# Pool-engine ordering around the selector set-up in the last image of the two-layer convolution and attention kernel

A Trainium2 kernel in raw Bass, reviewed for correctness before it was run.

## The reference

~~~python
import numpy as np
import jax
import jax.numpy as jnp
def _softmax(x, axis=-1):
    return jax.nn.softmax(x, axis=axis)
def _gelu(x):
    return jax.nn.gelu(x, approximate=True)
def _silu(x):
    return jax.nn.silu(x)
def _sigmoid(x):
    return jax.nn.sigmoid(x)
def _layernorm(x, axis=-1, eps=1e-5):
    m = jnp.mean(x, axis=axis, keepdims=True)
    v = jnp.var(x, axis=axis, keepdims=True)
    return (x - m) / jnp.sqrt(v + eps)
def _scatter_add(tgt, idx, src, axis=0):
    return tgt.at[idx].add(src)
def _segment_sum(src, seg, n):
    return jax.ops.segment_sum(src, seg, n)
kernel_name = 'mk_conv_seq_d2_conv_nchw64_685f7f'
def setup_inputs(seed: int = 0):
    np.random.seed(seed)
    _w = jnp.asarray
    def _rec_inputs():
        import jax
        import jax.numpy as jnp
        _gk = jax.random.key(seed)
        x = -0.0002023 + 1 * jax.random.normal(jax.random.fold_in(_gk, 1), (32, 64, 56, 56), jnp.float32)
        return x
    x = _rec_inputs()
    def _L0_conv_setup():
        import jax, jax.numpy as jnp
        import numpy as np
        G = 8
        CPG = 8
        C = G * CPG
        OC2 = CPG * (CPG + 1) // 2
        OC3 = CPG * (CPG + 1) * (CPG + 2) // 6
        CONV3_SCALE = 0.1
        _I2, _J2 = np.triu_indices(CPG)
        _T3 = np.array([(i, j, k) for i in range(CPG) for j in range(i, CPG) for k in range(j, CPG)], dtype=np.int32)
        _I3, _J3, _K3 = (_T3[:, 0], _T3[:, 1], _T3[:, 2])
        key = jax.random.key(seed)
        ks = jax.random.split(key, 5)
        B, H, W = (32, 56, 56)
        inp = jax.random.normal(ks[0], (B, C, H, W), dtype=jnp.float32)
        W2 = jax.random.normal(ks[1], (G, CPG, OC2), dtype=jnp.float32) * (1.0 / np.sqrt(OC2))
        b2 = jax.random.normal(ks[2], (C,), dtype=jnp.float32) * 0.01
        W3 = jax.random.normal(ks[3], (G, CPG, OC3), dtype=jnp.float32) * (1.0 / np.sqrt(OC3))
        b3 = jax.random.normal(ks[4], (C,), dtype=jnp.float32) * 0.01
        beta2 = jnp.ones((1, C, 1, 1), dtype=jnp.float32)
        beta3 = jnp.ones((1, C, 1, 1), dtype=jnp.float32)
        return {'inp': inp, 'W2': W2, 'b2': b2, 'W3': W3, 'b3': b3, 'beta2': beta2, 'beta3': beta3}
    _L0_conv_all = _L0_conv_setup()
    _L0_conv_in = {k: v for k, v in _L0_conv_all.items() if k in ('W2', 'b2', 'W3', 'b3', 'beta2', 'beta3', )}
    del _L0_conv_all
    def _L1_conv_setup():
        import jax, jax.numpy as jnp
        import numpy as np
        N, C, H, W = (8, 64, 56, 56)
        NL_C = 0.5
        EPS = 1e-05
        def _bn(x, gamma, beta, mean, var):
            inv = jax.lax.rsqrt(var + EPS)
            return (x - mean[:, None, None]) * (inv * gamma)[:, None, None] + beta[:, None, None]
        key = jax.random.key(seed)
        ks = jax.random.split(key, 11)
        l = jax.random.normal(ks[0], (N, C, H, W), jnp.float32)
        w_inside = jax.random.normal(ks[1], (C, C, 1, 1), jnp.float32) * 0.1
        gamma1 = jax.random.normal(ks[2], (C,), jnp.float32)
        beta1 = jax.random.normal(ks[3], (C,), jnp.float32)
        mean1 = jax.random.normal(ks[4], (C,), jnp.float32)
        var1 = jax.random.uniform(ks[5], (C,), jnp.float32, 0.5, 1.5)
        w_dw = jax.random.normal(ks[6], (C, 1, 3, 3), jnp.float32) * 0.1
        gamma2 = jax.random.normal(ks[7], (C,), jnp.float32)
        beta2 = jax.random.normal(ks[8], (C,), jnp.float32)
        mean2 = jax.random.normal(ks[9], (C,), jnp.float32)
        var2 = jax.random.uniform(ks[10], (C,), jnp.float32, 0.5, 1.5)
        return dict(l=l, w_inside=w_inside, gamma1=gamma1, beta1=beta1, mean1=mean1, var1=var1, w_dw=w_dw, gamma2=gamma2, beta2=beta2, mean2=mean2, var2=var2)
    _L1_conv_all = _L1_conv_setup()
    _L1_conv_in = {k: v for k, v in _L1_conv_all.items() if k in ('w_inside', 'gamma1', 'beta1', 'mean1', 'var1', 'w_dw', 'gamma2', 'beta2', 'mean2', 'var2', )}
    del _L1_conv_all
    return {
        "x": x,
        "L0_conv_W2": _L0_conv_in["W2"],
        "L0_conv_b2": _L0_conv_in["b2"],
        "L0_conv_W3": _L0_conv_in["W3"],
        "L0_conv_b3": _L0_conv_in["b3"],
        "L0_conv_beta2": _L0_conv_in["beta2"],
        "L0_conv_beta3": _L0_conv_in["beta3"],
        "L1_conv_w_inside": _L1_conv_in["w_inside"],
        "L1_conv_gamma1": _L1_conv_in["gamma1"],
        "L1_conv_beta1": _L1_conv_in["beta1"],
        "L1_conv_mean1": _L1_conv_in["mean1"],
        "L1_conv_var1": _L1_conv_in["var1"],
        "L1_conv_w_dw": _L1_conv_in["w_dw"],
        "L1_conv_gamma2": _L1_conv_in["gamma2"],
        "L1_conv_beta2": _L1_conv_in["beta2"],
        "L1_conv_mean2": _L1_conv_in["mean2"],
        "L1_conv_var2": _L1_conv_in["var2"],
    }
def reference(x, L0_conv_W2, L0_conv_b2, L0_conv_W3, L0_conv_b3, L0_conv_beta2, L0_conv_beta3, L1_conv_w_inside, L1_conv_gamma1, L1_conv_beta1, L1_conv_mean1, L1_conv_var1, L1_conv_w_dw, L1_conv_gamma2, L1_conv_beta2, L1_conv_mean2, L1_conv_var2):
    import jax
    import jax.numpy as jnp
    def _L0_conv_ref(inp, W2, b2, W3, b3, beta2, beta3):
        import jax, jax.numpy as jnp
        import numpy as np
        G = 8
        CPG = 8
        C = G * CPG
        OC2 = CPG * (CPG + 1) // 2
        OC3 = CPG * (CPG + 1) * (CPG + 2) // 6
        CONV3_SCALE = 0.1
        _I2, _J2 = np.triu_indices(CPG)
        _T3 = np.array([(i, j, k) for i in range(CPG) for j in range(i, CPG) for k in range(j, CPG)], dtype=np.int32)
        _I3, _J3, _K3 = (_T3[:, 0], _T3[:, 1], _T3[:, 2])
        B, Ch, H, Wd = inp.shape
        x = inp.reshape(B, G, CPG, H, Wd)
        p2 = x[:, :, _I2] * x[:, :, _J2]
        y2 = jnp.einsum('bgihw,goi->bgohw', p2, W2).reshape(B, Ch, H, Wd) + b2[None, :, None, None]
        p3 = x[:, :, _I3] * x[:, :, _J3] * x[:, :, _K3]
        y3 = jnp.einsum('bgihw,goi->bgohw', p3, W3).reshape(B, Ch, H, Wd) + b3[None, :, None, None]
        return inp + y2 * beta2 + y3 * beta3 * CONV3_SCALE
    def _L1_conv_ref(l, w_inside, gamma1, beta1, mean1, var1, w_dw, gamma2, beta2, mean2, var2):
        import jax, jax.numpy as jnp
        import numpy as np
        N, C, H, W = (8, 64, 56, 56)
        NL_C = 0.5
        EPS = 1e-05
        def _bn(x, gamma, beta, mean, var):
            inv = jax.lax.rsqrt(var + EPS)
            return (x - mean[:, None, None]) * (inv * gamma)[:, None, None] + beta[:, None, None]
        n, n_in, h, w = l.shape
        c_red = int(NL_C * n_in)
        g = jax.lax.conv_general_dilated(l, w_inside, (1, 1), 'VALID', dimension_numbers=('NCHW', 'OIHW', 'NCHW'))
        g = jnp.clip(_bn(g, gamma1, beta1, mean1, var1), 0.0, 6.0)
        theta = l[:, :c_red]
        f = jnp.einsum('niab,nicd->nabcd', theta, theta)
        f = jax.nn.softmax(f.reshape(n, h * w, h, w), axis=1)
        f = jax.nn.softmax(f.reshape(n, h * w, h * w), axis=2)
        f = f.reshape(n, h, w, h, w)
        out = jnp.einsum('nabcd,nicd->niab', f, g)
        out = out / h * w
        out = jax.lax.conv_general_dilated(out, w_dw, (1, 1), ((1, 1), (1, 1)), dimension_numbers=('NCHW', 'OIHW', 'NCHW'), feature_group_count=n_in)
        out = _bn(out, gamma2, beta2, mean2, var2)
        return out + l
    def _gn(v, G=32, eps=1e-5):
        B_, C_, H_, W_ = v.shape
        g = v.reshape(B_, G, C_ // G, H_, W_)
        m = jnp.mean(g, axis=(2, 3, 4), keepdims=True)
        s = jnp.var(g, axis=(2, 3, 4), keepdims=True)
        return ((g - m) / jnp.sqrt(s + eps)).reshape(v.shape)
    def _ln_c(v, eps=1e-6):
        m = jnp.mean(v, axis=1, keepdims=True)
        s = jnp.var(v, axis=1, keepdims=True)
        return (v - m) / jnp.sqrt(s + eps)
    def _ln_t(v, eps=1e-5):
        m = jnp.mean(v, axis=-1, keepdims=True)
        s = jnp.var(v, axis=-1, keepdims=True)
        return (v - m) / jnp.sqrt(s + eps)
    def _to_tokens(v):
        B_, C_, H_, W_ = v.shape
        return v.reshape(B_, C_, H_ * W_).transpose(0, 2, 1)
    def _from_tokens(t, like):
        B_, C_, H_, W_ = like.shape
        return t.transpose(0, 2, 1).reshape(B_, C_, H_, W_)
    x = _L0_conv_ref(x, L0_conv_W2, L0_conv_b2, L0_conv_W3, L0_conv_b3, L0_conv_beta2, L0_conv_beta3)
    x = _L1_conv_ref(x, L1_conv_w_inside, L1_conv_gamma1, L1_conv_beta1, L1_conv_mean1, L1_conv_var1, L1_conv_w_dw, L1_conv_gamma2, L1_conv_beta2, L1_conv_mean2, L1_conv_var2)
    return x
_drawn_inputs = setup_inputs
def setup_inputs(seed=0):
    import zlib
    import numpy as np
    out = dict(_drawn_inputs(seed))
    spreads = {'L0_conv_beta2': (1.0, 0.2), 'L0_conv_beta3': (1.0, 0.6)}
    factors = {'L0_conv_b2': 8.0,
     'L0_conv_b3': 54.061,
     'L1_conv_var1': 184.369,
     'L1_conv_w_inside': 13.028,
     'L1_conv_mean1': 8.694}
    for name, (base, spread) in spreads.items():
        noise = np.random.default_rng([zlib.crc32(name.encode()), seed]).standard_normal(out[name].shape)
        drawn = base * np.exp(spread * noise) if base else spread * noise
        out[name] = jnp.asarray(drawn.astype(out[name].dtype))
    for name, factor in factors.items():
        out[name] = (out[name] * factor).astype(out[name].dtype)
    return out
~~~

## The kernel before

This version failed with a data race:

~~~text
RaceCondition: Serialization hazard (Pool instruction with Q7 core 0 writing SBUF partitions 32-47 then Pool instruction with Q7 core 2 writing SBUF partitions 32-47): the earlier instruction is Pool instruction #1811 and engine Pool is only synchronized with Pool instructions through #1809 when the current instruction issues; two Q7 cores both reading, or both writing, the same 16 SBUF partitions at the same time can corrupt data and hang the Pool engine (seen on trn2 hardware). Make the Pool engine wait for the earlier instruction's completion before it issues the current one.
Earlier instruction:
I-7604 :  PL Memset out=[dt.float32@at_THL_set+8256:[[256, 1], [1, 64]]] mode=Const constant=1065353216  update:S[at_gcl]++1
Current instruction:
I-7608 :  PL TensorCopy wait:S[at_pef]>=1423 out=[dt.float32@at_ZP_set:[[3136, 128], [1, 1568]]] in=[dt.float32@at_ring_set:[[31360, 128], [1, 1568]]]  update:S[at_gadd]++1
~~~

Parts that the change does not touch are left out, as marked.

~~~python
from contextlib import ExitStack
import numpy as np
import concourse.bass as bass
import concourse.mybir as mybir
F32 = mybir.dt.float32
F32R = mybir.dt.float32r
ALU = mybir.AluOpType
ACT = mybir.ActivationFunctionType
AX = mybir.AxisListType
C, H, W = 64, 56, 56
HW = H * W
G, CPG = 8, 8
EPS = 1e-5
NCH = 7
NX = 4
CH = HW // NCH
EARLY = 8
NT = 25
HALF_KEYS = 24
PAIR = 2 * NT - 1
QC = 392
PIECES = ((0, 3), (3, 6), (6, 8))
NP = len(PIECES)
GROUPS = [range(a, b) for a, b in ((0, 4), (4, 8), (8, 12), (12, 16), (16, 19), (19, 22), (22, 25))]
LAST_GROUPS = GROUPS[:-1] + [range(22, 24), range(24, 25)]
BATCHES = [range(0, 7), range(7, 13), range(13, 19), range(19, 25)]
RING = 10
HALF = 1536
POOL_OF = (2, 2, 2, 2, 2, 1, 0)
POOLED = [t for g, (r, m) in enumerate(zip(GROUPS, POOL_OF)) for t in (r[:m] if g else r[1:1 + m])]
POOLED_IN = 5
LAT = 60
SHARE = 21
CENTRE_FIRST = (3, 4, 5, 0, 1, 2, 6, 7, 8)
SUM = -1
# ... lines 36 to 216 left out
def layer0(nc, ctx, memory, a, x, yd, hld, n_img):
    def sb(name, shape, dt=F32):
        return memory.enter_context(nc.sbuf_tensor("l0_" + name, shape, dt))
    def sem(name):
        return ctx.enter_context(nc.semaphore("l0_" + name))
    X2 = [sb(f"X2{i}", [128, HW]) for i in range(NX)]
    XH = [sb(f"XH{i}", [128, CH], F32R) for i in range(2)]
    XX = [sb(f"XX{i}", [128, CH], F32R) for i in range(4)]
    P2 = [sb(f"P2{i}", [128, 2, CH]) for i in range(3)]
    XB = [sb(f"XB{i}", [128, 4, CH]) for i in range(3)]
    U = [sb(f"U{i}", [128, 4, CH]) for i in range(3)]
    self_ = sb("self", [128, 3, 128])
    sel = sb("sel", [128, 3, 128], F32R)
    R = sb("R", [128, 32])
# ... lines 231 to 235 left out
    WT = sb("WT", [128, 2, 128])
# ... lines 237 to 240 left out
    YO = [sb(f"YO{i}", [128, HW]) for i in range(2)]
    TH = sb("TH", [128, HW // 4])
    HO = [sb(f"HO{i}", [128, HW // 4], F32R) for i in range(2)]
    LO = [sb(f"LO{i}", [128, HW // 4], F32R) for i in range(2)]
    SEL = memory.enter_context(nc.psum_tensor("l0_SEL", [128, 2, 2, 512], F32))
    TY = [memory.enter_context(nc.psum_tensor(f"l0_TY{i}", [128, 512], F32)) for i in range(4)]
# ... lines 247 to 262 left out
    NU = NCH * n_img
# ... lines 264 to 456 left out
def build(nc, a, out, n_img):
    x = a["x"].rearrange("n c h w -> n c (h w)")
    out = out.rearrange("n c h w -> n c (h w)")
    yd = nc.dram_tensor("yd", (n_img, C, HW), F32, kind="Internal").ap()
    hld = nc.dram_tensor("hld", (n_img, 2, 32, HW), F32, kind="Internal").ap()
# ... lines 462 to 465 left out
    with ctx:
        def sb(name, shape, dt=F32):
            return ctx.enter_context(nc.sbuf_tensor("at_" + name, shape, dt))
        def sem(name):
            return ctx.enter_context(nc.semaphore("at_" + name))
        THM = [sb(f"THM{i}", [128, HW], F32R) for i in range(2)]
        THS = sb("THS", [128, 2 * HALF], F32R)
        THL = sb("THL", [128, 2, 128], F32R)
        YT = [sb(f"YT{i}", [65, 896]) for i in range(2)]
        GT = [sb(f"GT{i}", [128, NT, C]) for i in range(2)]
        ZC = sb("ZC", [98, 32])
        MX = sb("MX", [128, 4, NP])
        NM = sb("NM", [128, 4])
        ZS = sb("ZS", [128, 4])
        RZ = sb("RZ", [128, 4])
        ones = sb("ones", [128, 3, 32])
        WG = sb("WG", [65, C])
# ... lines 483 to 491 left out
        ACC = sb("ACC", [128, 4, QC])
        ZACC = sb("ZACC", [128, 2, QC])
        OUTB = sb("OUTB", [128, HW // 2])
        CIN = sb("CIN", [128, 30, 58])
        ZB = sb("ZB", [128, 30, 56])
        ZP = sb("ZP", [128, HW])
        last = n_img - 1
        OUTL = GT[1 - last % 2][:, :, :].rearrange("p t c -> p (t c)")[:, 0:HW // 2]
        CINL = ZP[:, 0:30 * 58].rearrange("p (r w) -> p r w", w=58)
        spread = THL[:, :, :].bitcast(F32).rearrange("p i (k c) -> p (i k) c", c=64)
        PS = ctx.enter_context(nc.psum_tensor("at_S", [128, 2, 3, 512], F32))
        AV = [ctx.enter_context(nc.psum_tensor(f"at_AV{i}", [128, 512], F32)) for i in range(2)]
        att = nc.dram_tensor("att", (2, C, HW), F32, kind="Internal").ap()
        zd = nc.dram_tensor("zd", (2, HW), F32, kind="Internal").ap()
        rzd = nc.dram_tensor("rzd", (2, HW), F32, kind="Internal").ap()
        s_c = sem("c")
        s_thm = [sem(f"thm{i}") for i in range(2)]
        s_ths = [sem(f"ths{i}") for i in range(2)]
        s_thl = sem("thl")
        s_yt = [sem(f"yt{i}") for i in range(2)]
        s_acc = sem("acc")
        s_zc = sem("zc")
        s_rz = sem("rz")
        s_ep = sem("ep")
        s_out = sem("out")
        g_ms = sem("gms")
        g_w = sem("gw")
        g_done = sem("gdone")
        g_cl = sem("gcl")
        g_fin = sem("gfin")
        s_ol = sem("ol")
        s_halo = sem("halo")
        v_rl = sem("vrl")
        v_ol = sem("vol")
        v_sc = sem("vsc")
        v_bd = sem("vbd")
        pe_b = sem("peb")
        g_add = sem("gadd")
        a_sq = sem("asq")
        v_w = sem("vw")
        v_wt = sem("vwt")
        v_ms = sem("vms")
        v_nm = sem("vnm")
        v_fin = sem("vfin")
        v_m = sem("vm")
        v_r = sem("vr")
        v_ev = sem("vev")
        v_rc = sem("vrc")
        pe_s = sem("pes")
        pe_f = sem("pef")
        a_p1 = sem("ap1")
        a_p2 = sem("ap2")
        block = ctx.enter_context(nc.Block())
        def added(n, t, h):
            return 2 * (len(POOLED) * n + POOLED.index(t)) + h + 1
        def ready_at(n):
            return ended[index["o" if n == last else "z", n, len(groups(n, n_img)) - 1, 3 if n == last else 1]]
        def yt_of(k):
            if k in (2, 3):
                return THM[1][0:65, 896 * (k - 2):896 * (k - 1)].bitcast(F32)
            return YT[k % 2][:, :]
        @block.sync
        def _(e):
            def thm(n):
                if n >= 2:
                    e.wait_ge(pe_s, NP * (base(n - 2) + NT))
                elif n == 1:
                    e.wait_ge(pe_f, index["g", 0, 3, 0] + 1)
                for blk in range(4):
                    e.dma_start(THM[n % 2][32 * blk:32 * blk + 32, :].bitcast(F32), hld[n, blk % 2]).then_inc(s_thm[n % 2], 16)
            def ths(n, h):
                lo, hi = (0, HALF) if h == 0 else (HALF, 2 * HALF)
                if n >= 1:
                    e.wait_ge(pe_s, NP * (base(n - 1) + (n - 1) % 2 + (12 if h == 0 else 24)))
                for blk in range(4):
                    e.dma_start(THS[32 * blk:32 * blk + 32, lo:hi].bitcast(F32), hld[n, blk // 2, :, lo:hi])\
                     .then_inc(s_ths[h], 16)
            def thl(n):
                if n >= 2:
                    e.wait_ge(pe_s, NP * (PAIR * (n // 2 - 1) + NT))
                i = n % 2
                for blk in range(4):
                    e.dma_start(THL[32 * blk:32 * blk + 32, i, 64 * i:64 * i + 64].bitcast(F32),
                                hld[n, blk // 2, :, 2 * HALF:]).then_inc(s_thl, 16)
            def yt(n, b):
                k = 4 * n + b
                if k >= 4:
                    k_ = k - 2 if k >= 6 else k - 4
                    e.wait_ge(pe_f, index["g", k_ // 4, k_ % 4, 0] + 1)
                r = BATCHES[b]
                lo, hi = 128 * r[0], min(128 * (r[-1] + 1), HW)
                e.dma_start(yt_of(k)[0:64, 0:hi - lo], yd[n, :, lo:hi]).then_inc(s_yt[k % 2], 16)
            def acc_out(n, kind, i):
                e.wait_ge(v_ev, index[kind, n, len(GROUPS) - 1, i] + 1)
                if kind == "o":
                    for h in range(2):
                        q = 4 * h + i
                        e.dma_start(att[n % 2, :, QC * q:QC * q + QC], ACC[64 * h:64 * h + 64, i, :])\
                         .then_inc(s_acc, 16)
                else:
                    for j in range(4):
                        q = 4 * i + j
                        e.dma_start(zd[n % 2, QC * q:QC * q + QC].rearrange("(o q) -> o q", o=1),
                                    ZACC[32 * j:32 * j + 1, i, :]).then_inc(s_acc, 16)
            def z_in(n):
                e.wait_ge(s_acc, 256 * (n + 1))
                e.dma_start(ZC[:, :], zd[n % 2].rearrange("(p f) -> p f", f=32)).then_inc(s_zc, 16)
            def z_out(n):
                if n == 0:
                    e.wait_ge(g_ms, 9)
                else:
                    e.wait_ge(g_done, n)
                    e.wait_ge(s_out, 32 * n)
                halves = [(slice(64 * h, 64 * h + 64), *((0, 29, 1) if h == 0 else (27, 56, 0)), h) for h in range(2)]
                for p, r0, r1, d0, h in halves:
                    e.dma_start(CIN[p, d0:d0 + 29, 1:57],
                                att[n % 2, :, W * r0:W * r1].rearrange("c (r w) -> c r w", w=W)).then_inc(s_ep, 16)
                    e.dma_start(OUTB[p, :], yd[n, :, HW // 2 * h:HW // 2 * (h + 1)]).then_inc(s_ep, 16)
                e.wait_ge(v_rc, n + 1)
                e.dma_start(rzd[n % 2].rearrange("(p f) -> p f", f=32), ZC[:, :]).then_inc(s_rz, 16)
                e.wait_ge(s_rz, 16 * (n + 1))
                for p, r0, r1, d0, h in halves:
                    e.dma_start(ZB[p, d0:d0 + 29, :].rearrange("p r w -> p (r w)"),
                                rzd[n % 2, W * r0:W * r1].partition_broadcast(64)).then_inc(s_ep, 16)
            def store(n):
                e.wait_ge(g_done, n + 1)
                for h in range(2):
                    e.dma_start(out[n, :, HW // 2 * h:HW // 2 * (h + 1)], OUTB[64 * h:64 * h + 64, :])\
                     .then_inc(s_out, 16)
            def last_in():
                if last:
                    e.wait_ge(pe_f, index["o", last - 1, len(GROUPS) - 1, 3] + 1)
                for h in range(2):
                    e.dma_start(OUTL[64 * h:64 * h + 64, :], yd[last, :, HW // 2 * h:HW // 2 * (h + 1)]).then_inc(s_ol, 16)
            def last_out():
                e.wait_ge(v_bd, 3)
                e.wait_ge(v_sc, 2)
                e.dma_start(CINL[64:128, 0, 1:57], CINL[0:64, 28, 1:57]).then_inc(s_halo, 16)
                e.dma_start(CINL[0:64, 29, 1:57], CINL[64:128, 1, 1:57]).then_inc(s_halo, 16)
                for done, r0, r1 in ((v_fin, 0, SHARE), (g_fin, SHARE, 28)):
                    e.wait_ge(done, 1)
                    for h in range(2):
                        e.dma_start(out[last, :, HW // 2 * h + W * r0:HW // 2 * h + W * r1],
                                    OUTL[64 * h:64 * h + 64, W * r0:W * r1]).then_inc(s_out, 16)
            todo = []
            for n in range(n_img):
                f = base(n)
                if n >= 1:
                    todo.append((f - NT + 1.2, thm, (n,)))
                    todo.append((f - NT + 14, ths, (n, 0)))
                    todo.append((f + 1.1, ths, (n, 1)))
                    for b in range(4):
                        todo.append((ended[index["g", n, b, 0]] - 5 + 0.01 * b, yt, (n, b)))
                if n >= 2:
                    todo.append((f - NT + 15, thl, (n,)))
                r = ready_at(n)
                if n == last:
                    todo.append((r + 15, last_out, ()))
                    continue
                for kind, m in (("o", 4), ("z", 2)):
                    for i in range(m):
                        todo.append((ended[index[kind, n, len(GROUPS) - 1, i]] + 1, acc_out, (n, kind, i)))
                todo.append((r + 1.5, z_in, (n,)))
                todo.append((r + 4, z_out, (n,)))
                todo.append((ready_at(n + 1) + 3.9 if n + 1 < last else r + 24, store, (n,)))
                if n + 1 == last:
                    todo.append((r + 8, last_in, ()))
            def early():
                e.wait_ge(g_ms, 7)
                thm(0)
                for h in range(2):
                    ths(0, h)
                for n in range(min(2, n_img)):
                    thl(n)
                e.wait_ge(v_ms, 3)
                for b in range(4):
                    yt(0, b)
            l0_sync(e, early)
            for _, f, args in sorted(todo, key=lambda v: v[0]):
                f(*args)
            e.wait_ge(s_out, 32 * n_img + 32)
        @block.gpsimd
        def _(e):
            e.memset(ones[:, 0, :], 1.0).then_inc(g_ms, 1)
            e.memset(ones[:, 1:3, :], 0.0).then_inc(g_ms, 1)
            e.wait_ge(g_ms, 2)
            for i in range(2):
                used, rest = (slice(64 * i, 64 * i + 64), slice(64 - 64 * i, 128 - 64 * i))
                e.memset(ones[used, 1 + i, :], 1.0).then_inc(g_ms, 1)
                e.memset(GT[i][rest, HALF_KEYS, :], 0.0).then_inc(g_ms, 1)
                e.wait_ge(g_ms, 4 + 2 * i)
            e.memset(THL[:, :, :].bitcast(F32), 0.0).then_inc(g_ms, 1)
            l0_gpsimd(e)
            l0_stored(e)
            e.memset(CIN[:, :, :], 0.0).then_inc(g_ms, 1)
            e.memset(ZB[:, :, :], 0.0).then_inc(g_ms, 1)
            k = [0]
            def link(ins):
                ins.then_inc(g_w, 1)
                k[0] += 1
                e.wait_ge(g_w, k[0])
            O3 = OUTB[:, :].rearrange("p (r w) -> p r w", w=W)
            T3 = ZB[:, 1:29, :]
            def add(n, t, h):
                s = base(n) + t
                v = ring[:, s % RING, HW // 2 * h:HW // 2 * (h + 1)]
                z = ZP[:, HW // 2 * h:HW // 2 * (h + 1)]
                e.wait_ge(a_p2, s + 1)
                if n == last and t == POOLED[0] and h == 0:
                    if n:
                        e.wait_ge(pe_s, NP * (base(n - 1) + NT))
                    e.memset(spread[:, :, :], 0.0).then_inc(g_cl, 1)
                    e.wait_ge(g_cl, 1)
                    for j in range(4):
                        e.memset(spread[32 * j:32 * j + 1, j, :], 1.0).then_inc(g_cl, 1)
                if t == POOLED[0]:
                    if n:
                        e.wait_ge(pe_f, index["z", n - 1, POOLED_IN, h] + 1)
                    e.tensor_copy(z, v).then_inc(g_add, 1)
                else:
                    e.wait_ge(g_add, added(n, t, h) - 2)
                    e.tensor_tensor(z, z, v, ALU.add).then_inc(g_add, 1)
            def convolve(n, step):
                v, part = divmod(step - 2, 2)
                i, j = divmod(v, 3)
                if step == 0:
                    e.wait_ge(s_ep, 96 * (n + 1))
                    link(e.tensor_tensor(CIN[:, :, 1:57], CIN[:, :, 1:57], ZB[:, :, :], ALU.mult))
                elif step == 1:
                    link(e.tensor_scalar(OUTB[:, :], OUTB[:, :], 1.0, bq[:, 4:5], ALU.mult, ALU.add))
                elif part == 0:
                    link(e.tensor_scalar(T3, CIN[:, i:i + 28, j:j + 56], w9[:, v:v + 1], 0.0, ALU.mult, ALU.add))
                elif v < 8:
                    link(e.tensor_tensor(O3, O3, T3, ALU.add))
                else:
                    e.tensor_tensor(O3, O3, T3, ALU.add).then_inc(g_done, 1)
            def last_rows():
                O3 = OUTL.rearrange("p (r w) -> p r w", w=W)[:, SHARE:28, :]
                T3 = ZB[:, 0:28 - SHARE, :]
                e.wait_ge(v_ol, 1)
                e.wait_ge(v_bd, 3)
                e.wait_ge(v_sc, 4)
                for k_, v in enumerate(CENTRE_FIRST):
                    i, j = divmod(v, 3)
                    if k_ == 3:
                        e.wait_ge(s_halo, 32)
                    link(e.tensor_scalar(T3, CINL[:, SHARE + i:28 + i, j:j + 56], w9[:, v:v + 1], 0.0, ALU.mult, ALU.add))
                    ins = e.tensor_tensor(O3, O3, T3, ALU.add)
                    if k_ < 8:
                        link(ins)
                ins.then_inc(g_fin, 1)
            e.wait_ge(v_wt, 1)
            for what, n, i in pool_order:
                if what == "add":
                    add(*n, i)
                else:
                    convolve(n, i)
            last_rows()
        @block.scalar
        def _(e):
            for dst, src in ((bn1[:, 0:4, :].rearrange("p a c -> p (a c)"), a["bn1"].partition_broadcast(65)),
                             (bn1[0:64, 4, :], a["wg"]), (bn2[:, 0:4], a["bn2"]), (w9[:, :], a["w9"])):
                e.dma_start(dst, src).then_inc(s_c, 16)
            e.wait_ge(v_w, 2)
            e.activation(bn1[:, 3, :], bn1[:, 3, :], ACT.Sqrt).then_inc(a_sq, 1)
            e.activation(bn2[:, 3:4], bn2[:, 3:4], ACT.Sqrt).then_inc(a_sq, 1)
            l0_scalar(e)
            def first(s):
                i = s % 4
                e.wait_ge(v_nm, s + 1)
                if s >= 4:
                    e.wait_ge(v_r, s - 3)
                v = ring[:, s % RING, :]
                e.activation(v, v, ACT.Exp, bias=NM[:, i:i + 1], accum_out=ZS[:, i:i + 1]).then_inc(a_p1, 1)
            def second(s):
                i = s % 4
                e.wait_ge(v_r, s + 1)
                v = ring[:, s % RING, :]
                e.activation(v, v, ACT.Exp, scale=RZ[:, i:i + 1]).then_inc(a_p2, 1)
            for s in range(total + 1):
                if s < total:
                    first(s)
                if s >= 1:
                    second(s - 1)
        @block.vector
        def _(e):
            k = [0]
            def link(ins):
                ins.then_inc(v_w, 1)
                k[0] += 1
                e.wait_ge(v_w, k[0])
            for i in range(2):
                e.memset(YT[i][64:65, :], 1.0).then_inc(v_ms, 1)
            e.memset(THM[1][64:65, 0:2 * 896].bitcast(F32), 1.0).then_inc(v_ms, 1)
            e.wait_ge(s_c, 16 * 4)
            link(e.tensor_scalar(bn1[:, 3, :], bn1[:, 3, :], EPS, None, ALU.add))
            link(e.tensor_scalar(bn2[:, 3:4], bn2[:, 3:4], EPS, None, ALU.add))
            e.wait_ge(a_sq, 2)
            link(e.reciprocal(bn1[:, 3, :], bn1[:, 3, :]))
            link(e.tensor_tensor(bn1[:, 0, :], bn1[:, 0, :], bn1[:, 3, :], ALU.mult))
            link(e.tensor_tensor(bn1[:, 2, :], bn1[:, 2, :], bn1[:, 0, :], ALU.mult))
            link(e.tensor_tensor(WG[0:64, :], bn1[0:64, 4, :], bn1[0:64, 0, :], ALU.mult))
            link(e.tensor_tensor(WG[64:65, :], bn1[64:65, 1, :], bn1[64:65, 2, :], ALU.subtract))
            link(e.reciprocal(bq[:, 0:1], bn2[:, 3:4]))
            link(e.tensor_tensor(bq[:, 1:2], bn2[:, 0:1], bq[:, 0:1], ALU.mult))
            link(e.tensor_tensor(bq[:, 2:3], bn2[:, 2:3], bq[:, 1:2], ALU.mult))
            link(e.tensor_tensor(bq[:, 4:5], bn2[:, 1:2], bq[:, 2:3], ALU.subtract))
            e.tensor_scalar(w9[:, :], w9[:, :], bq[:, 1:2], float(W) / float(H), ALU.mult, ALU.mult)\
             .then_inc(v_wt, 1)
            l0_vector(e)
            def piece(k):
                s, c = divmod(k, NP)
                i = s % 4
                a_, b = PIECES[c]
                e.wait_ge(pe_s, k + 1)
                if s >= RING and c == 0:
                    for m, u in tiles_of(s - RING):
                        e.wait_ge(pe_f, index["z", m, group_of(m, u, n_img), 1] + 1)
                        if u in POOLED:
                            e.wait_ge(g_add, added(m, u, 1))
                if s >= 4 and c == 0:
                    e.wait_ge(v_nm, s - 3)
                e.tensor_scalar(ring[:, s % RING, QC * a_:QC * b].rearrange("p (b w) -> p b w", w=QC),
                                PS[:, k % 2, 0:b - a_, 0:QC], 1.0, None, ALU.mult, ALU.max,
                                accum_out=MX[:, i, c:c + 1]).then_inc(v_m, 1)
            def negmax(s):
                i = s % 4
                e.wait_ge(v_m, NP * (s + 1))
                if s >= 4:
                    e.wait_ge(a_p1, s - 3)
                e.tensor_reduce(NM[:, i:i + 1], MX[:, i, :], axis=AX.X, op=ALU.max, negate=True)\
                 .then_inc(v_nm, 1)
            def recip(s):
                i = s % 4
                e.wait_ge(a_p1, s + 1)
                if s >= 4:
                    e.wait_ge(a_p2, s - 3)
                e.reciprocal(RZ[:, i:i + 1], ZS[:, i:i + 1]).then_inc(v_r, 1)
            def shares(n):
                e.wait_ge(s_zc, 16 * (n + 1))
                e.reciprocal(ZC[:, :], ZC[:, :]).then_inc(v_rc, 1)
            def last_recip(i):
                e.wait_ge(v_ev, index["z", last, len(groups(last, n_img)) - 1, i] + 1)
                e.reciprocal(ZACC[:, i, :], ZACC[:, i, :]).then_inc(v_rl, 1)
            def last_rows():
                O3 = OUTL.rearrange("p (r w) -> p r w", w=W)[:, 0:SHARE, :]
                e.wait_ge(s_ol, 32)
                e.wait_ge(pe_f, index["z", last, POOLED_IN, 1] + 1)
                e.tensor_scalar(OUTL, OUTL, bq[:, 4:5], None, ALU.add).then_inc(v_ol, 1)
                for r in (CINL[:, 0, :], CINL[:, 29, :], CINL[:, 1:29, 0:58:57]):
                    e.memset(r, 0.0).then_inc(v_bd, 1)
                for k_ in (0, 3, 1, 2):
                    e.wait_ge(pe_b, k_ + 1)
                    if k_ == 0:
                        e.wait_ge(v_ev, len(fills))
                    e.tensor_tensor(CINL[:, 1 + 7 * k_:8 + 7 * k_, 1:57], ACC[:, k_, :].rearrange("p (r w) -> p r w", w=W),
                                    PS[:, k_ // 3, k_ % 3, 0:QC].rearrange("p (r w) -> p r w", w=W), ALU.mult)\
                     .then_inc(v_sc, 1)
                e.wait_ge(v_bd, 3)
                e.wait_ge(v_sc, 4)
                e.wait_ge(v_ol, 1)
                for k_, v in enumerate(CENTRE_FIRST):
                    i, j = divmod(v, 3)
                    if k_ == 3:
                        e.wait_ge(s_halo, 32)
                    ins = e.scalar_tensor_tensor(out=O3, in0=CINL[:, i:i + SHARE, j:j + 56], scalar=w9[:, v:v + 1],
                                                 in1=O3, op0=ALU.mult, op1=ALU.add)
                    if k_ < 8:
                        link(ins)
                ins.then_inc(v_fin, 1)
            def evacuate(f):
                fl, src = fills[f], AV[f % 2]
                e.wait_ge(pe_f, f + 1)
                if fl.kind == "g":
                    r = BATCHES[fl.i]
                    full = [t for t in r if t != HALF_KEYS]
                    h = 64 * (fl.n % 2)
                    spans = [(slice(0, 128), full[0], len(full))] + [(slice(h, h + 64), HALF_KEYS, 1)] * (HALF_KEYS in r)
                    for p, t0, m in spans:
                        o = t0 - r[0]
                        v = src[p, 64 * o:64 * (o + m)].rearrange("p (t c) -> p t c", c=64)
                        ins = e.tensor_scalar(GT[fl.n % 2][p, t0:t0 + m, :], v, 0.0, 6.0, ALU.max, ALU.min)
                elif fl.kind == "o":
                    v = ACC[:, fl.j, :]
                    if fl.i == 0:
                        if fl.n >= 1:
                            e.wait_ge(s_acc, 256 * fl.n)
                        else:
                            l0_stored(e)
                        ins = e.tensor_copy(v, src[:, 0:QC])
                    else:
                        ins = e.tensor_tensor(v, src[:, 0:QC], v, ALU.add)
                else:
                    v = ZACC[:, fl.j, :]
                    if fl.i == 0:
                        if fl.n >= 1:
                            e.wait_ge(s_acc, 256 * fl.n)
                        else:
                            l0_stored(e)
                        ins = e.tensor_copy(v, src[:, 0:QC])
                    else:
                        ins = e.tensor_tensor(v, src[:, 0:QC], v, ALU.add)
                ins.then_inc(v_ev, 1)
            acts = {"M": piece, "nm": negmax, "r": recip, "ev": evacuate}
            for n in range(last):
                late = dve_order.index(("ev", index["z", n, len(GROUPS) - 1, 1])) + 14
                dve_order.insert(late, ("rc", n))
            for i in range(2):
                end = dve_order.index(("ev", index["z", last, len(groups(last, n_img)) - 1, i])) + 1
                dve_order.insert(end, ("rl", i))
            acts["rc"] = shares
            acts["rl"] = last_recip
            for what, *args in dve_order:
                acts[what](*args)
            last_rows()
        @block.tensor
        def _(e):
# ... lines 909 to 969 left out
            for what, f, i in pe_order:
                if what == "S":
                    scores(f)
                else:
                    unit(f, i)
            e.wait_ge(g_cl, 5)
            e.wait_ge(v_m, NP * total)
            e.wait_ge(v_rl, 2)
# ... lines 978 to 1017 left out
def lay_out(inputs):
# ... lines 1019 to 1042 left out
    bn2 = np.stack([np.tile(vec[k], 2) for k in ("gamma2", "beta2", "mean2", "var2")], 1)
# ... lines 1044 to 1052 left out
def program(nc, arrays):
    a = {}
    for name, v in arrays.items():
        a[name] = nc.dram_tensor(f"in_{name}", v.shape, mybir.dt.from_np(v.dtype), kind="ExternalInput").ap()
    n_img = arrays["x"].shape[0]
    out = nc.dram_tensor("out_0", (n_img, C, H, W), F32, kind="ExternalOutput").ap()
# ... lines 1059 to 1068 left out
~~~

## The change

For the last image, the reciprocal softmax sums are spread over the partitions by TensorE instead of going through DRAM. Pool builds the selector for this in the retired `THL` buffer: it zeroes the buffer, then sets one partition row of ones for each of the four column blocks. The change makes Pool wait for each one-row memset on `g_cl` before it goes on. The full-width copy into `ZP` then starts only after every narrow write has landed.

~~~diff
--- before.py
+++ after.py
@@ -703,8 +703,9 @@
                     e.memset(spread[:, :, :], 0.0).then_inc(g_cl, 1)
                     e.wait_ge(g_cl, 1)
                     for j in range(4):
                         e.memset(spread[32 * j:32 * j + 1, j, :], 1.0).then_inc(g_cl, 1)
+                        e.wait_ge(g_cl, 2 + j)
                 if t == POOLED[0]:
                     if n:
                         e.wait_ge(pe_f, index["z", n - 1, POOLED_IN, h] + 1)
                     e.tensor_copy(z, v).then_inc(g_add, 1)
~~~

## The check

The check is the build for the chip, then a run in the instruction-level simulator with its race detector on. The run must end, and the outputs must be finite and agree with the reference within bounds. The ways it can end:

A. it passes
B. a data race: two accesses to the same memory (SBUF, PSUM or DRAM) that nothing orders, a PSUM bank conflict among them
C. a semaphore race: a wait that different increments can meet, or an increment or clear that is not ordered with a wait and can change what the wait sees
D. deadlock or hang: instructions wait on each other for ever, whether the build finds the cycle, the simulator stops, or the run times out
E. NaN or inf turns up in an output or on the way
F. wrong values: finite, but they differ from the reference by more than the check allows
G. a read of memory that was never written or still holds another tile's data, or an access out of bounds
H. the build refuses the kernel: no space, an operand or instruction that the hardware rules do not allow, or a check of the builder such as low-precision accumulation
I. the chip stops the program with an error

## The review, before the run

**The changed code.** The reported hazard is between two Pool instructions. A one-partition memset at partition 32 runs on Q7 core 0, while the next full-width `tensor_copy(z, v)` writes partitions 32-47 from core 2. The Trainium skill's GPSIMD Engine Reference says consecutive Pool instructions are not a barrier between cores, so a completion wait is needed.

- The zeroing memset brings `g_cl` to 1 and is awaited. The memsets j=0..3 bring it to 2, 3, 4, 5, and the new line waits for `2 + j`, that is 2, 3, 4, 5.
- Each wait equals the running count. Only Pool increments `g_cl`, and the block runs once (`n == last and t == POOLED[0] and h == 0`). No wait is unreachable or ambiguous.
- The copy now issues with all four row memsets complete. Earlier full-width Pool work is behind `e.wait_ge(g_cl, 1)`.
- TensorE's `e.wait_ge(g_cl, 5)` still matches the total of five.

**Other narrow Pool writes.** The narrow start-up memsets of `ones` and `GT` use 64 partitions. They are separated by `g_ms` waits at 2, 4 and 6, and the failing run got past them. `add`, `convolve` and `last_rows` all start at partition 0 and cover 128 partitions, so each core keeps its own 16.

**Reuse of `THL` as `spread`.** Pool waits `pe_s >= NP * (base(n - 1) + NT)`. The reported wait `pe_f >= 1423`, at 46 fills per image, puts `last` at 31. Image 30 holds the pair's shared tile, so the last score read of `THL` is behind that wait.

**The tail, which the failing run had not reached.**
- `OUTL` aliases `GT[0]`. `last_in` waits for the final `"o"` fill of image 30. Image 31 uses `GT[1]`.
- `CINL` aliases `ZP`. DVE waits for `index["z", last, POOLED_IN, 1] + 1`, and the visible order makes that the last read of the pooled sum.
- Every element of `CINL` is written. Rows 0 and 29 and columns 0 and 57 are memset (`v_bd` 3), and four blocks of seven rows fill the interior (`v_sc` 4).
- Halo: blocks are written in the order 0, 3, 1, 2, so `v_sc >= 2` covers rows 1 and 28, the two DMA sources. The centre taps read rows 1-21 on DVE and 22-28 on Pool. Both engines wait `s_halo` 32 before other taps.
- DVE updates output rows 0-20 and Pool rows 21-27 after `v_ol`. The regions are disjoint and each accumulation is linked.
- `PS` blocks 0-3 lie in four separate banks. TensorE waits for `v_m` at `NP * total` before reusing them, and DVE reads behind `pe_b`.
- Each `ZACC` reciprocal follows its final evacuation, and TensorE waits for `v_rl` 2.
- `s_out` receives 31×32 + 64 = 1056, equal to `32 * n_img + 32`.
- `s_acc` receives 256 per image (eight `o` and eight `z` DMAs), matching its waits.

**Scratch reuse on Pool.** `convolve(30)` ends by reading `ZB`, and `last_rows` then overwrites `ZB[:, 0:7]`. There is no direct wait on `g_done`. Both are full-width, so each core touches only its own partitions in program order. If an add follows the convolution, it is also covered through `g_add`, `pe_f` and `v_sc`.

**Numerics and layout.** Column block `k_` of half h is q = 4h + `k_`, and `ZACC` stores q = 4i + j at partition 32j. So `spread[:, k_]` against `ZACC[:, h]` is the natural product. The other rows meet zeros and appear finite, since each j block has 32 sum rows.

**Least trusted place.** The TensorE broadcast after `v_rl` is not shown, so its operands and `pe_b` increments cannot be checked. The tail is also not exercised by the earlier run. The added waits cannot affect the build and add no cross-engine dependency.

A 79%, B 8%, C 1%, D 3%, E 1%, F 5%, G 1%, H 1%, I 1%.

Forecast: A

## The result

The version failed with a data race.

~~~text
RaceCondition: Single-core race (core 0)
WRITE(at_ZB) without proper synchronization with prior op READ(at_ZB) which is Pool instruction #1855, but this WRITE is only synchronized with Pool instructions through #1854.
Prior Instruction I-7715 :  PL TensorTensor wait:S[at_gw]>=589 out=[dt.float32@at_OUTB_set:[[1568, 128], [1, 1568]]] in=[dt.float32@at_OUTB_set:[[1568, 128], [1, 1568]], dt.float32@at_ZB_set+56:[[1680, 128], [1, 1568]]] op=AluOpType.add  update:S[at_gdone]++1
Current Instruction I-7719 :  PL TensorScalarPtr wait:S[at_vsc]>=4 out=[dt.float32@at_ZB_set:[[1680, 128], [1, 392]]] in=[dt.float32@at_ZP_set+1276:[[3136, 128], [58, 7], [1, 56]], dt.float32@at_w9_set+3:[[9, 128], [1, 1]], 0] op0=AluOpType.mult reverse0=False op1=AluOpType.add reverse1=False apply_transpose=False is_tensor_scalar_addr=False is_scalar_tensor_tensor=False is_tensor_tensor_scan=False negate_second_output=False  update:S[at_gw]++1
~~~

## The repair

A later version passed the same check. Against the failing version:

~~~diff
--- before.py
+++ after.py
@@ -723,18 +723,20 @@
                 elif part == 0:
                     link(e.tensor_scalar(T3, CIN[:, i:i + 28, j:j + 56], w9[:, v:v + 1], 0.0, ALU.mult, ALU.add))
                 elif v < 8:
                     link(e.tensor_tensor(O3, O3, T3, ALU.add))
                 else:
                     e.tensor_tensor(O3, O3, T3, ALU.add).then_inc(g_done, 1)
             def last_rows():
                 O3 = OUTL.rearrange("p (r w) -> p r w", w=W)[:, SHARE:28, :]
                 T3 = ZB[:, 0:28 - SHARE, :]
+                if last:
+                    e.wait_ge(g_done, last)
                 e.wait_ge(v_ol, 1)
                 e.wait_ge(v_bd, 3)
                 e.wait_ge(v_sc, 4)
                 for k_, v in enumerate(CENTRE_FIRST):
                     i, j = divmod(v, 3)
                     if k_ == 3:
                         e.wait_ge(s_halo, 32)
                     link(e.tensor_scalar(T3, CINL[:, SHARE + i:28 + i, j:j + 56], w9[:, v:v + 1], 0.0, ALU.mult, ALU.add))
                     ins = e.tensor_tensor(O3, O3, T3, ALU.add)
~~~

## Why

The two instructions in the message can both be matched to lines of code.

**The earlier one.** I-7715 adds `ZB` from offset 56, which is row 1 because rows are 56 wide, into `OUTB` and raises `at_gdone`. Only one line does that, the last step of `convolve`: `e.tensor_tensor(O3, O3, T3, ALU.add).then_inc(g_done, 1)` with `T3 = ZB[:, 1:29, :]`.

Its wait, `S[at_gw]>=589`, identifies the image. A convolution makes 19 linked instructions: steps 0 and 1, nine products and eight of the nine adds. 31 × 19 = 589, so this is the last step of the 31st convolution, image 30 of 32.

**The later one.** I-7719 writes 392 elements of `ZB` from offset 0. It reads `ZP` at offset 1276 and `w9` at 3. This is the first product in Pool's `last_rows`. There `T3 = ZB[:, 0:28 - SHARE, :]` is seven rows, 7 × 56 = 392. The first entry of `CENTRE_FIRST` is v = 3, so i = 1 and j = 0, and (21 + 1) × 58 = 1276.

**The overlap.** The read covers elements 56 to 1623 of each partition and the write covers 0 to 391. They share elements 56 to 391, rows 1 to 6.

**What orders them.** Every other step of `convolve` goes through `link`, which raises `g_w` and then waits for it. The final step raises `g_done` instead, and Pool never waits for `g_done`. Its last completion wait of its own is the 589 on `g_w`, which covers the product just before the add. That fits "only synchronized with Pool instructions through #1854".

`last_rows` then waits for `v_ol`, `v_bd` and `v_sc`. All three are raised by VectorE, and the message shows that none of them carries the completion of #1855. The wait on `s_halo` comes only at `k_ == 3`, after `ZB` has been rewritten three times.

**The change under review.** The added `e.wait_ge(g_cl, 2 + j)` has no part in this race. It did its own job. `last_rows()` stands after the loop over `pool_order`, so Pool had already gone past the memsets and the `tensor_copy` without the earlier report. The code on both sides of the new race is the same in the version before. That run stopped at the `tensor_copy` that follows #1811 and the other row memsets, ahead of this pair, so it never reached it.

**The repair.** `e.wait_ge(g_done, last)` at the head of `last_rows` is the line that removes the fault. `g_done` is raised once per convolution, for images 0 to 30, so it reaches 31 = `last` exactly when I-7715 completes. The first write of `ZB` therefore issues after the read has ended.

This is a true ordering of the two instructions and does not hide the report. It cannot deadlock, since all 31 increments stand earlier in Pool's own stream. `if last:` only skips the wait when there is one image and no convolution. The repair changes nothing else, and that version passed.

**Not settled.** `pool_order` is left out. The message still tells what stood between the last convolution step and `last_rows`: I-7715 and I-7719 leave room for three ids, which the waits on `v_ol`, `v_bd` and `v_sc` fill if each wait takes one, as the ids I-7604 to I-7608 of the earlier report suggest. So it seems that no `add` came in between. Whether moving the final add onto `link` as well would also do is not run.

## On a chip

Probably only the checker objects here. The Trainium skill's GPSIMD Engine Reference says a Q7 core starts the next instruction only after finishing its own share of the last, and both instructions cover all 128 partitions, so each core should read its rows of `ZB` before it overwrites them. No chip run is shown, so this rests on that page's account alone.

## The review in hindsight

The review found the exact pair and dismissed it: "There is no direct wait on `g_done`. Both are full-width, so each core touches only its own partitions in program order." That is an argument about the silicon, and the check is a race detector. It was assumed, without checking, that the detector grants program order on Pool.

Two things shown spoke against that. The earlier report already counted Pool against itself by completion: "engine Pool is only synchronized with Pool instructions through #1809". And `convolve` puts a `link` between full-width products and adds on the same `T3`, which program order would make needless. The final add is the one step that breaks this pattern.

The fallback, "If an add follows the convolution", was left as a condition. `pool_order` is left out, so the review could not settle it, but an unsettled condition did not close the suspicion.

The verdict on the changed lines was right: the counts 2 to 5 hold, and that hazard went away.

## What to carry to other kernels

When a chain of same-engine instructions waits on one semaphore, look at the last link. If it raises a different semaphore, find a wait or an explicit drain that covers it before the scratch buffer is used again. Off TensorE, judge a same-engine reuse by the completion waits and drains that the race detector counts, not by program order alone. A repair of one race report lets the run go further, so treat the code behind the old stopping point as not yet checked.
